# A change to a kernel

A Trainium2 kernel in raw Bass. Each change is traced through the code before it is run; then its result is given, and at the end why.

## The inputs

From the reference program:

~~~python
kernel_name = 'mk_decoder_postln_d2_seqx_r8_2e2f58'
~~~

The reference program's inputs, by name, type and shape:

~~~text
x: float32 [16, 128, 128]
ctx_1024: float32 [16, 120, 128]
mask_Bx1xSxS2_ik1: int32 [16, 1, 128, 120]
L0_attn_W_in: float32 [128, 512]
L0_attn_conv_w: float32 [256, 4]
L0_attn_conv_b: float32 [256]
L0_attn_W_x: float32 [256, 32]
L0_attn_W_dt: float32 [16, 256]
L0_attn_b_dt: float32 [256]
L0_attn_A_log: float32 [256, 16]
L0_attn_D: float32 [256]
L0_attn_W_out: float32 [256, 128]
L0_xattn_Wq: float32 [128, 128]
L0_xattn_bq: float32 [128]
L0_xattn_Wk: float32 [128, 128]
L0_xattn_bk: float32 [128]
L0_xattn_Wv: float32 [128, 128]
L0_xattn_bv: float32 [128]
L0_xattn_Wo: float32 [128, 128]
L0_xattn_bo: float32 [128]
L0_ffn_phi_w: float32 [2048, 128]
L0_ffn_phi_b: float32 [2048]
L0_ffn_expert_w: float32 [64, 128, 128]
L0_ffn_expert_b: float32 [64, 128]
L1_attn_past_kv: float32 [16, 8, 8]
L1_attn_W_qkv: float32 [128, 384]
L1_attn_gn_weight: float32 [16]
L1_attn_gn_bias: float32 [16]
L1_xattn_Wq: float32 [128, 128]
L1_xattn_bq: float32 [128]
L1_xattn_Wk: float32 [128, 128]
L1_xattn_bk: float32 [128]
L1_xattn_Wv: float32 [128, 128]
L1_xattn_bv: float32 [128]
L1_xattn_Wo: float32 [128, 128]
L1_xattn_bo: float32 [128]
L1_ffn_W_fc: float32 [512, 128]
L1_ffn_b_fc: float32 [512]
L1_ffn_A_fc: float32 [16, 128]
L1_ffn_B_fc: float32 [512, 16]
L1_ffn_W_proj: float32 [128, 512]
L1_ffn_b_proj: float32 [128]
L1_ffn_A_proj: float32 [16, 512]
L1_ffn_B_proj: float32 [128, 16]
~~~

## The kernel

This version passes the check below. Parts that the changes do not touch are left out, as marked.

~~~python
from contextlib import ExitStack
import numpy as np
import concourse.bass as bass
from concourse import mybir
from concourse.bass import ds
F32 = mybir.dt.float32
BF16 = mybir.dt.bfloat16
I32 = mybir.dt.int32
ALU = mybir.AluOpType
ACT = mybir.ActivationFunctionType
AX = mybir.AxisListType
NT, P, D = 16, 128, 128
NH, HD = 16, 8
SK = 120
# ... lines 15 to 21 left out
FF, R = 512, 16
FC = FF // P
# ... lines 24 to 27 left out
LN_MAMBA, LN_XA0, LN_MOE, LN_RET, LN_XA1, LN_FFN, LN_END = 0, 4, 20, 36, 52, 68, 72
OUT_DMAS = G
def build(nc, a, out):
    ctx = ExitStack()
    with ctx:
        def sb(name, shape, dt=F32):
            return ctx.enter_context(nc.sbuf_tensor(name, shape, dt))
# ... lines 35 to 37 left out
        arena = sb("arena", [P, NT * E])
        X = sb("X", [P, NT, D])
        slots = sb("slots", [P, 2, E])
        slotsT = sb("slotsT", [P, 2, EC_N, P])
        phiT = sb("phiT", [P, E])
        phib = sb("phib", [P, E], BF16)
        spare = sb("spare", [P, E])
        ident = sb("ident", [P, P])
        identb = sb("identb", [P, P], BF16)
        onesb = sb("onesb", [P, P], BF16)
        mean_w = sb("mean_w", [P, P])
        hmask = sb("hmask", [P, NH])
        selcol = sb("selcol", [P, NS])
        mhalf = sb("mhalf", [P, 16])
        xs = sb("xs", [P, 2, D])
        xr = sb("xr", [P, 2, D])
        xT = sb("xT", [P, 2, 256])
        lny = sb("lny", [P, 2, GT, D])
        lnst = sb("lnst", [P, 2, GT, 6])
        lnmv = sb("lnmv", [P, 2, GT, 2])
        lnve = sb("lnve", [P, 2, GT])
        lnrs = sb("lnrs", [P, 2, GT])
        wa = sb("wa", [P, 2, 4, D])
        ab = sb("ab", [P, 2, 3])
        abr = sb("abr", [P, 2, D])
        sel9 = sb("sel9", [P, 4 * (HD + 1)])
        sel8 = sb("sel8", [P, 4 * HD])
        sel4 = sb("sel4", [P, P])
        rC = sb("rC", [P, NT, PS])
# ... lines 67 to 72 stand in the diff
            v = arena[:, off[0]:off[0] + cols]
            off[0] += cols
            assert off[0] <= NT * E
            return v if dt == F32 else v.bitcast(dt)
        xconv = carve(NC * NT * P).rearrange("p (c n) -> p c n", c=NC)
        sz = carve(NC * NT * P).rearrange("p (c n) -> p c n", c=NC)
        dt_all = carve(NC * NT * P).rearrange("p (c n) -> p c n", c=NC)
        dtx_all = carve(NC * NT * P).rearrange("p (c n) -> p c n", c=NC)
        dA = carve(2 * 4 * GW).rearrange("p (b n) -> p b n", b=2)
        dBx = carve(2 * 4 * GW).rearrange("p (b n) -> p b n", b=2)
        hb = [dBx[:, 0, :], dBx[:, 1, :], spare[:, :], slotsT[:, 1, :, :].rearrange("p c n -> p (c n)")]
        Bb = slots
        Bs = carve(NT * P // 2, BF16)
        sel = carve(NS * P // 2, BF16).rearrange("p (n m) -> p n m", n=NS)
        w_in = carve(2 * DI)
        cwb = carve(DI * KC).rearrange("p (d k) -> p d k", k=KC)
        wk = carve(KC * DI).rearrange("p (k d) -> p k d", k=KC)
        wx = carve(NC * P).rearrange("p (c n) -> p c n", c=NC)
        wdt = carve(DI)
        wout = carve(NC * D).rearrange("p (c n) -> p c n", c=NC)
        alog = carve(NC * NS).rearrange("p (c n) -> p c n", c=NC)
        Am = carve(NC * NS).rearrange("p (c n) -> p c n", c=NC)
        convb, bdt, Dv = carve(NC), carve(NC), carve(NC)
        xTp = carve(2 * GT * (P + KC - 1)).rearrange("p (b j n) -> p b j n", b=2, j=GT)
        xs4 = carve(2 * GW).rearrange("p (b j n) -> p b j n", b=2, j=GT)
        bres = spare[:, 0:GW]
        dtin = spare[:, GW:2 * GW]
        sp_l = dA[:, 0, :].rearrange("p (c n) -> p c n", c=4)[:, 0:2, :]
# ... lines 101 to 108 stand in the diff
        escale = carve(2).rearrange("p (b n) -> p b n", b=2)
        qT = carve(2 * P).rearrange("p (b n) -> p b n", b=2)
        kT = carve(2 * SK).rearrange("p (b n) -> p b n", b=2)
        kexp = carve(2 * NH * SK).rearrange("p (b h n) -> p b h n", b=2, h=NH)
        vaug = carve(2 * NH * 32).rearrange("p (b h n) -> p b h n", b=2, h=NH)
        poT = carve(2 * 4 * P).rearrange("p (b r n) -> p b r n", b=2, r=4)
        nmx = carve(2 * NH).rearrange("p (b h n) -> p b h n", b=2, n=1)
        sc = carve(2 * NH * SK).rearrange("p (b h n) -> p b h n", b=2, h=NH)
        pT = carve(2 * NH * P).rearrange("p (b h n) -> p b h n", b=2, h=NH)
        rden = carve(2 * NH).rearrange("p (b h n) -> p b h n", b=2, n=1)
        on = carve(2 * D).rearrange("p (b n) -> p b n", b=2)
        oT = carve(2 * D).rearrange("p (b n) -> p b n", b=2)
        wraw = carve(4 * D).rearrange("p (i n) -> p i n", i=4)
        top_attn = off[0]
        EC = arena[:, :].rearrange("p (t e) -> p t e", t=NT)
        xtl = slotsT[:, 0, :, :]
        xtlT = slotsT[:, 1, :, :]
        phir = slotsT[:, 0, :, :]
        lgc = slotsT[:, :, :, :].rearrange("p b c n -> p b (c n)")
# ... lines 128 to 155 left out
        wf1 = carve(FC * D).rearrange("p (c n) -> p c n", c=FC)
        wf2 = carve(FF)
        tq1 = carve(FF)
        tq2 = carve(FF)
        bfcr = carve(FC)
        bpr = carve(D)
        afc = carve(D)
        bfc = carve(FC * R).rearrange("p (c r) -> p c r", c=FC)
        apj = carve(FF)
        bpj = carve(R)
# ... lines 166 to 174 left out
        ld_eb, ld_ret, ld_xa1, ld_ffn = (sem(f"ld_{n}") for n in ("eb", "ret", "xa1", "ffn"))
# ... lines 176 to 181 left out
        lny_s, lnst_s, lnmv_s, lnve_s, lnrs_s, x_ready = (sem(n) for n in ("ln_y", "ln_stats", "ln_mv", "ln_ve", "ln_rstd", "x_ready"))
# ... lines 183 to 188 left out
        a_s, a_max, a_sub, a_exp, a_pt, a_ptc, a_pv, a_po, a_sel = (sem(f"a_{n}") for n in ("s", "max", "sub", "exp", "pt", "ptc", "pv", "po", "sel"))
        a_rden, a_on, a_ot, a_otc, a_out, a_flag, a_bvo, a_bias = (sem(f"a_{n}") for n in ("rden", "on", "ot", "otc", "out", "flag", "bvo", "bias"))
        e_xs, e_tr, e_xT, e_log, e_lgc, e_mxp, e_mxn, e_subD, e_subC, e_expD, e_expC = (sem(f"e_{n}") for n in ("xs", "tr", "xT", "log", "lgc", "mxp", "mxn", "subD", "subC", "expD", "expC"))
        e_sum, e_sumC, e_rD, e_rC, e_Dn, e_xt, e_pb, e_phi, e_fold, e_sum32 = (sem(f"e_{n}") for n in ("sum", "sumC", "rD", "rC", "Dn", "xt", "pb", "phi", "fold", "sum32"))
        y_xt, y_clip, y_mv, y_ve, y_tanh, y_tr, y_trc, y_mm, y_out = (sem(f"y_{n}") for n in ("xt", "clip", "mv", "ve", "tanh", "tr", "trc", "mm", "out"))
        c_np, c_nv, c_tr, c_ca, c_cv, c_y = (sem(f"c_{n}") for n in ("np", "nv", "tr", "ca", "cv", "y"))
        r_xs, r_xr, r_tr, r_xT, r_qkv, r_cr, r_qk, r_crc, r_v, r_qe, r_s, r_rd, r_pv, r_po, r_sel = (sem(f"r_{n}") for n in ("xs", "xr", "tr", "xT", "qkv", "cr", "qk", "crc", "v", "qe", "s", "rd", "pv", "po", "sel"))
        r_r, r_mv, r_m1, r_d, r_v2, r_m2, r_ve, r_rs, r_t1 = (sem(f"r_{n}") for n in ("r", "mv", "m1", "d", "v2", "m2", "ve", "rs", "t1"))
        f_w, f_wp, f_wt, f_wc, f_xs, f_tr, f_xT, f_h, f_g, f_o = (sem(f"f_{n}") for n in ("w", "wp", "wt", "wc", "xs", "tr", "xT", "h", "g", "o"))
# ... lines 198 to 213 left out
        def at(step, t):
            step(t // 2, t % 2)
        def steps(eng, step, first=-2, last=NT):
            for t in range(first, 2):
                at(step, t)
            with eng.Fori(1, NT // 2 - 2) as j:
                step(j, 0)
                step(j, 1)
            for t in range(NT - 4, last + 1):
                at(step, t)
# ... lines 224 to 232 left out
        def _(sp):
# ... lines 234 to 236 left out
                sp.dma_start(dst[:, :], a[name]).then_inc(ld_const, 16)
            sp.dma_start(sel4[0:4, :], a["c_sel4"]).then_inc(ld_const, 16)
            sp.dma_start(xs4[:, 1, :, :], xt[:, GT:2 * GT, :]).then_inc(ld_xs4[1], 16)
            for dst, name in ((convb, "L0_attn_conv_b"), (bdt, "L0_attn_b_dt"), (Dv, "L0_attn_D")):
                sp.dma_start(dst, a[name].rearrange("(c p) -> p c", p=P), allow_slow_non_contiguous=True).then_inc(ld_mamba, 16)
            sp.dma_start(alog, a["L0_attn_A_log"].rearrange("(c p) n -> p c n", p=P)).then_inc(ld_mamba, 16)
            sp.dma_start(wout, a["L0_attn_W_out"].rearrange("(c p) n -> p c n", p=P)).then_inc(ld_mamba, 16)
            sp.dma_start(wdt[0:R, :], a["L0_attn_W_dt"]).then_inc(ld_mamba, 16)
            sp.wait_ge(set_w, 1)
            wxr = a["L0_attn_W_x"].rearrange("(c p) n -> p c n", p=P)
            for q in range(4):
                sp.dma_start(wx[:, :, 32 * q:32 * q + NS],
                             wxr[:, :, (0 if q == 0 else NS):(NS if q == 0 else 2 * NS)]).then_inc(ld_mamba, 16)
            sp.dma_start(X[:, :, :], xt).then_inc(ld_x, 16)
            for g in range(2, G):
                sp.wait_ge(m_tr, g - 1)
                sp.dma_start(xs4[:, g % 2, :, :], xt[:, GT * g:GT * g + GT, :]).then_inc(ld_xs4[g % 2], 16)
            for i, n in enumerate(("Wq", "Wk", "Wv", "Wo")):
                sp.dma_start(wa[:, 0, i, :], a["L0_xattn_" + n]).then_inc(ld_attn, 16)
            for lay in range(2):
# ... lines 257 to 263 stand in the diff
                    if not (num(u) and u < 2):
                        sp.wait_ge(a_tr, u - 1)
                    sp.dma_start(ctxb[0:SK, par, :], tile(a["ctx_1024"].rearrange("t s d -> s t d"), t)).then_inc(ld_ctx[par], 16)
                    if lay == 0:
                        if not (num(t) and t < 2):
                            sp.wait_ge(a_mb, t - 1)
                        sp.dma_start(maskb[:, par, :], tile(a["mask_Bx1xSxS2_ik1"].rearrange("t o q k -> q t (o k)"), t)).then_inc(ld_mask[par], 16)
                pairs(sp, NT, step)
            attn_loads(0)
            sp.wait_ge(e_log, 4 * NT)
            sp.dma_start(phiT[0:4, :].rearrange("p (c h) -> p c h", c=EC_N), a["L0_ffn_expert_b"].rearrange("(c n) h -> n c h", n=4)).then_inc(ld_eb, 16)
            sp.wait_ge(y_xt, 4)
            ewv = a["L0_ffn_expert_w"].rearrange("(b n) d h -> b d n h", b=4)
            for b in range(4):
                if b >= len(ring):
                    sp.wait_ge(y_mm, b - len(ring) + 1)
                sp.dma_start(ring[b % len(ring)], ewv[b]).then_inc(ld_ew[b], 16)
            sp.wait_ge(c_np, (max(off_ret, off_attn) + E - 1) // E)
            sp.wait_ge(c_nv, (max(off_ret, off_attn) + E - 1) // E)
            sp.wait_ge(c_tr, 4 * 3)
            sp.dma_start(decay, a["c_decay"]).then_inc(ld_ret, 16)
            sp.dma_start(wqkv, a["L1_attn_W_qkv"]).then_inc(ld_ret, 16)
            sp.dma_start(kvl, a["L1_attn_past_kv"].rearrange("h d e -> (h d) e")).then_inc(ld_ret, 16)
            sp.dma_start(gnw, a["L1_attn_gn_weight"].partition_broadcast(P)).then_inc(ld_ret, 16)
            sp.dma_start(gnb, a["L1_attn_gn_bias"].partition_broadcast(P)).then_inc(ld_ret, 16)
            sp.wait_ge(c_np, NT)
            sp.wait_ge(c_nv, NT)
            sp.dma_start(wf1, a["L1_ffn_W_fc"].rearrange("(c p) d -> p c d", p=P)).then_inc(ld_ffn, 16)
            sp.dma_start(wf2, a["L1_ffn_W_proj"]).then_inc(ld_ffn, 16)
            sp.dma_start(bfcr, a["L1_ffn_b_fc"].rearrange("(c p) -> p c", p=P), allow_slow_non_contiguous=True).then_inc(ld_ffn, 16)
            sp.dma_start(bpr, a["L1_ffn_b_proj"].partition_broadcast(P)).then_inc(ld_ffn, 16)
            sp.dma_start(afc[0:R, :], a["L1_ffn_A_fc"]).then_inc(ld_ffn, 16)
# ... lines 296 to 302 stand in the diff
                sp.wait_ge(x_ready, LN_FFN + g + 1)
                sp.dma_start(ot[:, GT * g:GT * g + GT, :], X[:, GT * g:GT * g + GT, :]).then_inc(stored, 16)
            sp.wait_ge(stored, 16 * OUT_DMAS)
        @block.gpsimd
        def _(pool):
            def ln_rstd(e, par, k):
                pool.wait_ge(lnmv_s, e + 1)
                pool.sem_inc(passed_pool, 1)
                pool.tensor_scalar(lnve[:, par, 0:k], lnmv[:, par, 0:k, 1], LN_EPS, None, ALU.add).then_inc(lnve_s, 1)
                pool.wait_ge(lnve_s, e + 1)
                pool.tensor_tensor(lnrs[:, par, 0:k], lnve[:, par, 0:k], mhalf[:, 0:k], ALU.pow).then_inc(lnrs_s, 1)
            pool.memset(mhalf[:, :], -0.5)
            pool.memset(mean_w[:, :], 1.0 / P)
            pool.memset(onesb[:, :], 1.0).then_inc(set_p, 1)
            pool.wait_ge(set_p, 1)
            def scan_reset(g, k):
                kk = 8 * g + k
                pool.wait_ge(m_dA, kk + 1)
                v = dA[:, k % 2, :].rearrange("p (s n) -> p s n", n=P)[:, :, 0:1]
                pool.memset(v, 0.0).then_inc(m_dz, 1)
            def times_B(g, q):
# ... lines 324 to 327 left out
                pool.tensor_tensor(hb[(2 * q + 1) % 4].rearrange("p (s n) -> p s n", s=4), Bb[:, q % 2, :].rearrange("p (s n) -> p s n", s=4),
                                   mid(dtx_all[:, 1, ds(GW * g, GW)], 4), ALU.mult).then_inc(m_dBp, 1)
# ... lines 330 to 339 left out
            def attention(lay, ln0):
                def stage(t, par):
# ... lines 342 to 345 left out
                def step(j, par):
                    t = 2 * j + par
                    u = NT * lay + t
                    if num(t) and t == -2:
                        stage(0, 0)
                    if num(t) and t == 0:
                        pool.wait_ge(a_bias, lay + 1)
                    if ok(t + 3):
                        stage(t + 3, 1 - par)
# ... lines 355 to 358 left out
                    if ok(t + 2):
# ... lines 360 to 362 left out
                        pool.tensor_tensor(kexp[:, par, :, :], mid(kT[:, par, :], NH), bc(hmask[:, :].unsqueeze(2), SK),
                                           ALU.mult).then_inc(a_kexp, 1)
# ... lines 365 to 368 left out
            pool.wait_ge(x_ready, LN_XA0)
            xa0 = attention(0, LN_XA0)
            steps(pool, xa0, last=NT - 1)
            def dispatch(j, par):
# ... lines 373 to 377 left out
                if ok(t):
                    pool.wait_ge(e_rD, t + 1)
                    v = slots[:, par, :].rearrange("p (n s) -> p n s", s=PS)
                    pool.tensor_tensor(v, v, bc(rD[:, par, :].unsqueeze(2), PS), ALU.mult).then_inc(e_Dn, 1)
# ... lines 382 to 389 left out
            at(xa0, NT)
            pool.wait_ge(x_ready, LN_MOE)
            steps(pool, dispatch, first=0)
            for b in range(4):
# ... lines 394 to 397 left out
                pool.tensor_scalar(bnm[:, k], mv[:, :, 0], -1.0, None, ALU.mult).then_inc(y_ve, 1)
# ... lines 399 to 401 left out
                pool.tensor_tensor(bof[:, k], bnm[:, k], brs[:, k], ALU.mult).then_inc(y_ve, 1)
            pool.wait_ge(e_rC, NT)
            def combine(j, par):
                t = 2 * j + par
                if ok(t + 2):
# ... lines 407 to 412 left out
                    pool.tensor_tensor(dst[:, 0:NP, :], v[:, 0:NP, :], mid(tile(rC, t + 2), NP), ALU.mult).then_inc(c_np, 1)
                if ok(t):
                    ln_rstd(LN_MOE + t, par, 1)
            steps(pool, combine, last=NT - 2)
            pool.wait_ge(ld_ret, 16 * 5)
            def stage(t, par):
# ... lines 419 to 421 left out
            def retention(j, par):
                t = 2 * j + par
                if num(t) and t == -2:
                    stage(0, 0)
                if ok(t + 3):
                    stage(t + 3, 1 - par)
# ... lines 428 to 434 left out
                if ok(t + 2):
# ... lines 436 to 438 left out
                    pool.tensor_tensor(qexp[:, par, :, :], mid(qkT[:, par, 0:P], NH), bc(hmask[:, :].unsqueeze(2), P),
                                       ALU.mult).then_inc(r_qe, 1)
# ... lines 441 to 443 left out
            pool.wait_ge(x_ready, LN_MOE + 3)
# ... lines 445 to 448 left out
            pool.wait_ge(x_ready, LN_RET)
# ... lines 450 to 453 left out
            steps(pool, retention, first=2, last=NT - 2)
            xa1 = attention(1, LN_XA1)
            pool.wait_ge(x_ready, LN_RET + 3)
            pool.wait_ge(r_tr, NT)
            pool.wait_ge(r_rd, 2 * NT)
            at(xa1, -2)
            at(retention, NT - 1)
            at(xa1, -1)
            at(retention, NT)
            at(retention, NT + 1)
            pool.wait_ge(x_ready, LN_XA1)
            steps(pool, xa1, first=0, last=NT - 2)
# ... lines 466 to 471 left out
            pool.wait_ge(x_ready, LN_XA1 + GT)
            pool.wait_ge(ld_ffn, 16 * 8)
            stage_group(0, 0)
            at(xa1, NT - 1)
            pool.wait_ge(x_ready, LN_XA1 + 2 * GT)
            stage_group(1, 1)
            at(xa1, NT)
            pool.wait_ge(x_ready, LN_FFN)
# ... lines 480 to 484 left out
        def _(act):
# ... lines 486 to 502 left out
            def steps_soft(g):
# ... lines 504 to 506 left out
                act.copy(dtin[0:R, :], bank[0:R, 7, :]).then_inc(m_dtin, 1)
# ... lines 508 to 551 left out
            def attention(lay, ln0):
# ... lines 553 to 561 left out
                def probsT(u, par, r):
# ... lines 563 to 565 left out
                    act.copy(pT[0:SK, par, 4 * r:4 * r + 4, :], bank[0:SK, 6 + r % 2, :].rearrange("p (h n) -> p h n", h=4)).then_inc(a_ptc, 1)
                def step(j, par):
                    t = 2 * j + par
                    u = NT * lay + t
                    if ok(t + 2):
# ... lines 571 to 573 left out
                        act.copy(xT[:, par, 0:P + SK], bank[:, 1, 0:P + SK]).then_inc(a_xT, 1)
                    if ok(t + 2):
# ... lines 576 to 580 left out
                        A(kT[:, par, :], bank[:, 0, P:P + SK], ACT.Identity, bias=ab[:, lay, 1:2]).then_inc(a_qk, 1)
# ... lines 582 to 591 left out
                        probsT(u, par, 1)
                        probsT(u, par, 2)
                        probsT(u, par, 3)
                    if ok(t + 1):
                        probs(u + 1, 1 - par, 1)
                    if ok(t):
                        act.wait_ge(a_pv, u + 1)
                        if not (num(u) and u < 2):
                            act.wait_ge(a_sel, u - 1)
                        act.copy(poT[:, par, :, :], bank[:, 6, :].rearrange("p (r n) -> p r n", r=4)).then_inc(a_po, 1)
                return step
            act.wait_ge(ld_attn, 16 * 12)
            act.wait_ge(x_ready, LN_XA0)
            act.dma_start(phir, a["L0_ffn_phi_w"].rearrange("(c p) d -> p c d", p=P)).then_inc(ld_moe, 16)
            for i, n in enumerate(("Wq", "Wk", "Wv", "Wo")):
                act.dma_start(wraw[:, i, :], a["L1_xattn_" + n]).then_inc(ld_xa1, 16)
            act.wait_ge(set_w, 2)
            pb_row = a["L0_ffn_phi_b"].rearrange("(o n) -> o n", o=1)
            for row in (0, 64, 96):
# ... lines 611 to 622 stand in the diff
                    act.wait_ge(e_tr, t - 1)
                    act.sem_inc(passed_act, 1)
                act.copy(xs[:, par, :], tile(X, t)).then_inc(e_xs, 1)
            def dispatch(j, par):
                t = 2 * j + par
                if num(t) and t == -2:
                    stage(0, 0)
                if ok(t + 2):
                    act.wait_ge(e_tr, t + 3)
                    if not (num(t) and t < 0):
                        act.wait_ge(e_log, 4 * t + 4)
                    act.copy(xT[:, par, 0:P], bank[:, 3, 0:P]).then_inc(e_xT, 1)
                if ok(t + 3):
                    stage(t + 3, 1 - par)
                if ok(t + 2):
                    if not (num(t) and t < 0):
                        act.wait_ge(e_subD, t + 1)
                        act.wait_ge(e_subC, t + 1)
                    for b in range(4):
# ... lines 642 to 649 left out
            act.wait_ge(x_ready, LN_XA0 + 3)
            at(dispatch, -2)
            at(xa0, NT - 1)
            at(dispatch, -1)
            at(xa0, NT)
            act.wait_ge(x_ready, LN_MOE)
            steps(act, dispatch, first=0)
# ... lines 657 to 676 left out
            steps(act, combine, last=NT - 2)
# ... lines 678 to 691 left out
                    if not (num(t) and t < 0):
                        act.wait_ge(r_s, 2 * t + 2)
                        act.wait_ge(r_qe, t + 1)
                        act.wait_ge(r_cr, t + 1)
                    act.copy(qkT[:, par, :], bank[:, 0, 0:2 * P]).then_inc(r_qk, 1)
                if ok(t):
                    act.wait_ge(r_pv, t + 1)
                    if not (num(t) and t < 2):
                        act.wait_ge(r_sel, t - 1)
                    act.copy(rpo[:, par, :, :], bank[:, 6, :].rearrange("p (r n) -> p r n", r=4)).then_inc(r_po, 1)
            at(retention, -2)
            at(combine, NT - 1)
            at(retention, -1)
            at(combine, NT)
            steps(act, retention, first=0, last=NT - 2)
            act.preload_act_table_set("exp_and_others")
            xa1 = attention(1, LN_XA1)
            act.wait_ge(r_rd, 2 * NT)
            at(xa1, -2)
# ... lines 711 to 716 stand in the diff
            act.copy(bT[0:R, FF:FF + D], bank[0:R, 7, 0:D]).then_inc(f_wc, 1)
            act.wait_ge(f_wt, 3)
# ... lines 719 to 726 stand in the diff
                if not (num(g) and g < 2):
                    act.wait_ge(f_h, 4 * (g - 1))
                act.copy(fxT[:, par, :], bank[:, 0, :]).then_inc(f_xT, 1)
                for c in range(FC):
                    act.wait_ge(f_h, 4 * g + c + 1)
                    if c == 0 and not (num(g) and g < 2):
                        act.wait_ge(f_o, g - 1)
                    A(hT[:, par, c, :], bank[:, 2 + c, :], ACT.Gelu, bias=bfcr[:, c:c + 1]).then_inc(f_g, 1)
            step(0, 0)
            at(xa1, NT - 1)
            step(0, 1)
            at(xa1, NT)
            with act.Fori(1, G // 2) as j:
                step(j, 0)
                step(j, 1)
        @block.vector
        def _(dve):
            TT, TS, STT, RED = dve.tensor_tensor, dve.tensor_scalar, dve.scalar_tensor_tensor, dve.tensor_reduce
            def ln_stats(e, par, acc, res, k):
# ... lines 746 to 756 left out
            def ln_norm(e, par, t, k):
                dve.wait_ge(lnrs_s, e + 1)
                for i in range(k):
                    ins = TS(tile(X, t + i), lny[:, par, i, :], lnmv[:, par, i, 0:1], lnrs[:, par, i:i + 1], ALU.subtract, ALU.mult)
                ins.then_inc(x_ready, 1)
# ... lines 762 to 764 left out
            for k in range(KC):
                ins = TT(wk[:, k, :], w_in[:, 0:DI], cwb[:, :, k], ALU.mult)
# ... lines 767 to 771 left out
            for g in range(G):
# ... lines 773 to 783 left out
                for c in range(NC):
                    ins = TS(sp_r[:, c, :], bank[:, 5 + c, :], bdt[:, c:c + 1], 0.0, ALU.add, ALU.max)
# ... lines 786 to 790 left out
                TT(dtx_all[:, :, gw], dt_all[:, :, gw], xconv[:, :, gw], ALU.mult).then_inc(m_dtx, 1)
            dve.wait_ge(m_A, 1)
            TS(Am, Am, -1.0, None, ALU.mult).then_inc(m_A, 1)
            dve.wait_ge(m_dtx, G)
            def times_B(g, q):
# ... lines 796 to 799 left out
                TT(hb[2 * q % 4].rearrange("p (s n) -> p s n", s=4), Bb[:, q % 2, :].rearrange("p (s n) -> p s n", s=4),
                   mid(dtx_all[:, 0, ds(GW * g, GW)], 4), ALU.mult).then_inc(m_dBx, 1)
            def scan(g, q, c):
# ... lines 803 to 806 left out
                dve.tensor_tensor_scan(h, dA[:, c, :], h, 0.0, ALU.mult, ALU.add).then_inc(m_h, 1)
            def gate(g, c):
# ... lines 809 to 812 left out
                STT(yTm[:, c, :], xconv[:, c, ds(GW * g, GW)], Dv[:, c:c + 1], bank[:, 4 + c, :], ALU.mult, ALU.add).then_inc(m_y, 1)
                dve.wait_ge(m_y, n + 1)
                TT(yTm[:, c, :], yTm[:, c, :], sz[:, c, ds(GW * g, GW)], ALU.mult).then_inc(m_y, 1)
# ... lines 816 to 837 left out
            def attention(lay, ln0):
                def mask_bias(j, par, t):
# ... lines 840 to 843 left out
                    TS(mflag[:, par, :], maskb[:, par, :], 0.0, None, ALU.is_equal).then_inc(a_flag, 1)
                    dve.wait_ge(a_flag, 2 * t + 1)
                    TS(mbias[:, par, :], mflag[:, par, :], MASKED, None, ALU.mult).then_inc(a_mb, 1)
                    RED(allm[:, par, :], mflag[:, par, :], AX.X, ALU.min).then_inc(a_flag, 1)
                    dve.wait_ge(a_flag, 2 * t + 2)
                    TS(escale[:, par, :], allm[:, par, :], -(HD ** -0.5), HD ** -0.5, ALU.mult, ALU.add).then_inc(a_esc, 1)
                def shift(u, par, hf):
# ... lines 851 to 853 left out
                    s = bank[:, 2 + 2 * hf:4 + 2 * hf, 0:4 * SK].rearrange("p b (h n) -> p b h n", h=4)
# ... lines 855 to 857 left out
                    TT(sc[:, par, 8 * hf:8 * hf + 8, :].rearrange("p (b h) n -> p b h n", b=2), s,
                       m.to_broadcast([P, 2, 4, SK]), ALU.subtract).then_inc(a_sub, 1)
                dve.memset(vaug[:, :, :, HD + 1:32], 0.0)
                dve.memset(vaug[:, :, :, HD:HD + 1], 1.0)
                def step(j, par):
# ... lines 863 to 866 left out
                    if ok(t - 1):
# ... lines 868 to 873 left out
                        TT(on[:, 1 - par, :].rearrange("p (h n) -> p h n", h=NH), o[:, :, 0:HD], bc(rden[:, 1 - par, :, :], HD), ALU.mult).then_inc(a_on, 1)
                    if ok(t + 1):
                        shift(u + 1, 1 - par, 1)
                    if ok(t - 2):
                        ln_norm(ln0 + t - 2, par, t - 2, 1)
                    if ok(t - 1):
                        dve.wait_ge(a_out, u)
                        dve.wait_ge(a_xr, u)
                        ln_stats(ln0 + t - 1, 1 - par, bank[:, 1, 0:D], xr[:, 1 - par, :], 1)
                    if ok(t + 2):
                        if lay == 0:
                            mask_bias(j + 1, par, t + 2)
                        dve.wait_ge(a_qk, u + 3)
                        if not (num(u) and u < 0):
                            dve.wait_ge(a_pv, u + 1)
                        dve.tensor_copy(vaug[0:SK, par, :, 0:HD], bank[0:SK, 0, 256:384].rearrange("p (h n) -> p h n", h=NH)).then_inc(a_v, 1)
                return step
            def output_bias(lay):
                dve.wait_ge(a_bvo, lay + 1)
                TT(abr[:, lay, :], abr[:, lay, :], bank[:, 7, 0:D], ALU.add).then_inc(a_bias, 1)
            dve.wait_ge(ld_attn, 16 * 12)
            dve.memset(slots[:, 0, :], 0.0).then_inc(set_w, 1)
# ... lines 896 to 901 stand in the diff
            TT(slots[:, 1, :], slots[:, 0, :], phib[:, :], ALU.subtract).then_inc(e_pb, 1)
            dve.wait_ge(e_pb, 2)
            dve.tensor_copy(phib[64:128, :], slots[64:128, 1, :]).then_inc(e_pb, 1)
# ... lines 905 to 911 stand in the diff
                lg = lgc[:, 1 - par, :].rearrange("p (n s) -> p n s", s=PS)
                if ok(t + 1):
                    dve.wait_ge(e_lgc, 4 * (t + 1) + 4)
                    if not (num(t) and t < 1):
                        dve.wait_ge(e_rC, t)
                    RED(mxp[:, 1 - par, :], lg.rearrange("p n s -> p s n"), AX.X, ALU.max).then_inc(e_mxp, 1)
                if ok(t):
                    dve.wait_ge(e_expD, t + 1)
                    RED(mxn[:, par, :], slots[:, par, :].rearrange("p (n s) -> p n s", s=PS), AX.X, ALU.add).then_inc(e_sum, 1)
                    dve.wait_ge(e_sum, t + 1)
                    dve.reciprocal(rD[:, par, :], mxn[:, par, :]).then_inc(e_rD, 1)
                if ok(t + 1):
                    if not (num(t) and t < 1):
                        dve.wait_ge(e_rD, t)
                    RED(mxn[:, 1 - par, :], lg, AX.X, ALU.max).then_inc(e_mxn, 1)
                    dve.wait_ge(e_mxn, t + 2)
                    if not (num(t) and t < 1):
                        dve.wait_ge(e_xt, t)
                    TT(slots[:, 1 - par, :].rearrange("p (n s) -> p n s", s=PS), lg, bc(mxn[:, 1 - par, :].unsqueeze(2), PS), ALU.subtract).then_inc(e_subD, 1)
                if ok(t):
# ... lines 932 to 934 left out
                    dve.reciprocal(tile(rC, t), mxp[:, par, :]).then_inc(e_rC, 1)
            at(dispatch, -1)
            at(xa0, NT)
            ln_norm(LN_XA0 + NT - 1, 1, NT - 1, 1)
            steps(dve, dispatch, first=0)
            bst = lny[:, :, :, :].rearrange("p b j n -> p (b j n)")[:, 0:EC_N * 6].rearrange("p (c n) -> p c n", n=6)
            for b in range(4):
                dve.wait_ge(y_xt, b + 1)
                TS(xtl[:, 4 * b:4 * b + 4, :], bank[:, 4 + b, :].rearrange("p (c n) -> p c n", n=D), -33000.0, 65000.0, ALU.max, ALU.min).then_inc(y_clip, 1)
# ... lines 944 to 955 left out
            def combine(j, par):
                t = 2 * j + par
                if ok(t + 2):
# ... lines 959 to 964 left out
                    TT(dst[:, NP:NE, :], v[:, NP:NE, :], mid(tile(rC, t + 2), NE - NP), ALU.mult).then_inc(c_nv, 1)
# ... lines 966 to 976 left out
            steps(dve, combine, last=NT - 2)
            dve.wait_ge(ld_ret, 16 * 5)
            STT(kvbd.rearrange("p (h e) -> p h e", e=HD), mid(kvl, NH), float(NH * HD), bc(hmask[:, :].unsqueeze(2), HD), ALU.mult, ALU.mult).then_inc(set_v, 1)
            dve.memset(vpad[:, :, :, HD:32], 0.0)
            def decayed(t, par, hf):
# ... lines 982 to 984 left out
                TT(rd[:, par, 8 * hf:8 * hf + 8, :].rearrange("p (b h) n -> p b (h n)", b=2), bank[:, 2 + 2 * hf:4 + 2 * hf, :],
                   decay[:, 8 * hf:8 * hf + 8, :].rearrange("p (b h) n -> p b (h n)", b=2), ALU.mult).then_inc(r_rd, 1)
            def retention(j, par):
# ... lines 988 to 998 left out
                if ok(t - 2):
                    dve.wait_ge(r_rs, t - 1)
                    TS(gt1[:, par, :], gr[:, par, :], gsc[:, par, 0:1], gsc[:, par, 3:4], ALU.subtract, ALU.mult).then_inc(r_t1, 1)
                    dve.wait_ge(r_t1, 2 * t - 3)
                    TT(gt2[:, par, :].rearrange("p (h e) -> p h e", e=HD), gt1[:, par, :].rearrange("p (h e) -> p h e", e=HD),
                       bc(gnw.unsqueeze(2), HD), ALU.mult).then_inc(r_t1, 1)
# ... lines 1005 to 1009 left out
                if ok(t - 1):
# ... lines 1011 to 1015 left out
                    TS(gmv[:, q, 0:1], gsc[:, q, 1:2], gsc[:, q, 1:2], gmv[:, q, 1:2], ALU.mult, ALU.add).then_inc(r_v2, 1)
# ... lines 1017 to 1022 left out
                    dve.tensor_copy(vpad[:, par, :, 0:HD], bank[:, 0, 2 * P:3 * P].rearrange("p (h n) -> p h n", h=NH)).then_inc(r_v, 1)
                if ok(t - 1):
                    dve.wait_ge(r_m2, t)
                    TS(gsc[:, q, 2:3], bank[:, 7, P + 1:P + 2], LN_EPS, None, ALU.add).then_inc(r_ve, 1)
                if ok(t - 2):
                    ln_norm(LN_RET + t - 2, par, t - 2, 1)
            at(retention, -2)
            at(combine, NT - 1)
            at(retention, -1)
            at(combine, NT)
            at(retention, 0)
            dve.wait_ge(ld_ffn, 16 * 8)
            RED(amx[:, 0:1], wf1.rearrange("p c n -> p (c n)"), AX.X, ALU.max, apply_absolute_value=True)
            RED(amx[:, 1:2], wf2, AX.X, ALU.max, apply_absolute_value=True).then_inc(f_w, 1)
            steps(dve, retention, first=1, last=NT - 2)
            xa1 = attention(1, LN_XA1)
            at(xa1, -2)
            dve.wait_ge(f_w, 2)
            TS(amx[:, 4:6], amx[:, 2:4], 1.0 / QMAX, None, ALU.mult).then_inc(f_wp, 1)
# ... lines 1042 to 1049 stand in the diff
                dve.wait_ge(f_wp, n + 2)
                TS(tq, tq, -QMAX - 1.0, amx[:, 4 + i:5 + i], ALU.max, ALU.mult).then_inc(f_wp, 1)
                dve.wait_ge(f_wp, n + 3)
# ... lines 1053 to 1064 stand in the diff
            ln_norm(LN_XA1 + NT - 1, 1, NT - 1, 1)
            def step(j, par):
                g = 2 * j + par
                if not (num(g) and g == 0):
                    ln_norm(LN_FFN + g - 1, 1 - par, GT * (g - 1), GT)
                dve.wait_ge(f_o, g + 1)
                dve.wait_ge(f_xs, 2 * g + 2)
                ln_stats(LN_FFN + g, par, bank[:, 6 + par, :].rearrange("p (j n) -> p j n", j=GT), fr4[:, par, :, :], GT)
            pairs(dve, G, step)
            ln_norm(LN_FFN + G - 1, 1, GT * (G - 1), GT)
        @block.tensor
        def _(pe):
            MM = pe.matmul
            I = ident[:, :]
            def transpose_x(g):
                par = g % 2
                pe.wait_ge(ld_xs4[par], 16 * (g // 2 + 1))
                if g >= 1:
                    pe.wait_ge(m_xT, g)
# ... lines 1084 to 1101 left out
            def steps_and_B(g):
# ... lines 1103 to 1112 left out
                for c in range(NC):
                    MM(bank[:, 5 + c, :], wdt[0:R, P * c:P * c + P], dtin[0:R, :], start=True, stop=True).then_inc(m_dtp, 1)
# ... lines 1115 to 1164 left out
            def attention(lay, ln0):
                wq, wkk, wv, wo = (wa[:, lay, i, :] for i in range(4))
                def scores(u, par, hf):
# ... lines 1168 to 1173 left out
                    for b in (2 * hf, 2 * hf + 1):
                        ins = MM(bank[:, 2 + b, 0:4 * SK], qT[:, par, :], kexp[:, par, 4 * b:4 * b + 4, :], start=True, stop=(lay == 1))
                        if lay == 0:
                            ins = MM(bank[:, 2 + b, 0:4 * SK].rearrange("p (h n) -> p h n", h=4), identb[:, :], mid(mbias[:, par, :], 4), start=False, stop=True)
                    ins.then_inc(a_s, 1)
                def probs_T(u, par, r):
                    if r % 2 == 0:
                        pe.wait_ge(a_exp, 2 * u + r // 2 + 1)
                    if r == 0 and not (num(u) and u == 0):
                        pe.wait_ge(a_po, u)
                    if r > 0 and not (num(u) and u == 0 and r == 1):
                        pe.wait_ge(a_ptc, 4 * u + r - 1)
                    for i in range(4):
                        ins = pe.transpose(bank[0:SK, 6 + r % 2, P * i:P * i + P], sc[:, par, 4 * r + i, :], I)
                    ins.then_inc(a_pt, 1)
                def step(j, par):
# ... lines 1190 to 1196 left out
                    if ok(t + 2):
                        pe.transpose(bank[:, 1, 0:P], xs[:, par, :], I)
                        pe.transpose(bank[:, 1, P:P + SK], ctxb[0:SK, par, :], ident[0:SK, 0:SK]).then_inc(a_tr, 1)
                    if ok(t + 1):
                        scores(u + 1, 1 - par, 0)
                    if ok(t + 2):
# ... lines 1203 to 1207 left out
                        MM(bank[:, 0, P:P + SK], wkk, xT[:, par, P:P + SK], start=True, stop=True)
                        MM(bank[0:SK, 0, 256:384], xT[:, par, P:P + SK], wv, start=True, stop=True).then_inc(a_qkv, 1)
                    if ok(t - 1):
                        pe.wait_ge(a_po, u)
# ... lines 1212 to 1223 left out
                    if ok(t - 1):
                        pe.wait_ge(a_otc, u)
                        MM(bank[:, 1, 0:D], oT[:, 1 - par, :], wo, start=True, stop=True).then_inc(a_out, 1)
                    if ok(t):
                        probs_T(u, par, 2)
                        probs_T(u, par, 3)
                        pe.wait_ge(a_v, u + 1)
                        for r in range(4):
                            if r in (0, 3):
                                pe.wait_ge(a_ptc, 4 * u + (3 if r == 0 else 4))
                            for i in range(4):
                                ins = MM(bank[32 * i:32 * i + 32, 6, P * r:P * r + P], vaug[0:SK, par, 4 * r + i, :], pT[0:SK, par, 4 * r + i, :],
                                         start=True, stop=True, skip_group_check=True)
                        ins.then_inc(a_pv, 1)
                return step
            pe.wait_ge(ld_attn, 16 * 12)
            def output_bias(lay):
                MM(bank[:, 7, 0:D], ab[:, lay, 2:3].to_broadcast([P, P]), wa[:, lay, 3, :], start=True, stop=True).then_inc(a_bvo, 1)
            pe.wait_ge(x_ready, LN_XA0)
# ... lines 1243 to 1249 stand in the diff
                ins = pe.transpose(bank[:, 6, P * i:P * i + P], wraw[:, i, :], I)
            ins.then_inc(set_w, 1)
            pe.wait_ge(set_w, 4)
            pe.wait_ge(a_bias, 1)
            output_bias(1)
            pe.wait_ge(ld_moe, 64)
            for b in range(4):
                if b == 1:
                    pe.wait_ge(a_bias, 2)
                if b >= 2:
                    pe.wait_ge(e_phi, b - 1)
# ... lines 1261 to 1266 stand in the diff
                t = 2 * j + par
                if ok(t + 2):
                    pe.wait_ge(e_xs, t + 3)
                    if not (num(t) and t < -1):
                        pe.wait_ge(e_xT, t + 2)
                    pe.transpose(bank[:, 3, 0:P], xs[:, par, :], I).then_inc(e_tr, 1)
                if ok(t - 1):
                    pe.wait_ge(e_Dn, t)
                    for c in range(EC_N):
                        ins = MM(bank[:, 4 + c // 4, P * (c % 4):P * (c % 4) + P], slots[:, 1 - par, P * c:P * c + P], tile(X, t - 1),
                                 start=(num(t) and t == 1 and c % 4 == 0), stop=(num(t) and t == NT), skip_group_check=True)
                        if num(t) and t == NT and c % 4 == 3:
                            ins.then_inc(y_xt, 1)
                    if not (num(t) and t == NT):
                        ins.then_inc(e_xt, 1)
                if ok(t + 2):
                    pe.wait_ge(e_xT, t + 3)
                    for b in range(4):
                        if b > 1 or not (num(t) and t < -1):
# ... lines 1286 to 1299 left out
            at(xa0, NT - 1)
            at(dispatch, -1)
            at(xa0, NT)
            pe.wait_ge(x_ready, LN_MOE)
            steps(pe, dispatch, first=0)
# ... lines 1305 to 1349 left out
            steps(pe, combine, last=NT - 2)
            pe.wait_ge(ld_ret, 16 * 5)
            pe.wait_ge(set_v, 2)
            def scores(t, par, hf):
                if hf == 0:
                    pe.wait_ge(r_qe, t + 1)
                if not (num(t) and t == 0):
                    pe.wait_ge(r_rd, 2 * (t - 1) + hf + 1)
# ... lines 1358 to 1360 left out
            def retention(j, par):
# ... lines 1362 to 1391 left out
                if ok(t):
                    pe.wait_ge(r_v, t + 1)
                    pe.wait_ge(r_rd, 2 * t + 2)
# ... lines 1395 to 1399 left out
                                     start=True, stop=True, skip_group_check=True)
                    ins.then_inc(r_pv, 1)
                if ok(t - 1):
                    pe.wait_ge(r_v2, t)
                    MM(bank[:, 7, P + 1:P + 2], mean_w[:, :], gmv[:, 1 - par, 0:1], start=True, stop=True).then_inc(r_m2, 1)
            pe.wait_ge(c_ca, 2 * NT)
            pe.wait_ge(c_cv, 2 * NT)
            at(retention, -2)
            at(combine, NT - 1)
            pe.wait_ge(lny_s, LN_RET)
            at(retention, -1)
            at(combine, NT)
            steps(pe, retention, first=0, last=NT - 2)
            xa1 = attention(1, LN_XA1)
            pe.wait_ge(r_xT, NT)
            pe.wait_ge(r_qk, NT)
            pe.wait_ge(r_v, NT)
            at(xa1, -2)
            at(retention, NT - 1)
# ... lines 1419 to 1424 stand in the diff
            ins.then_inc(f_wt, 1)
            MM(bank[0:R, 7, 0:D], bpj, I, start=True, stop=True).then_inc(f_wt, 1)
            pe.wait_ge(f_wc, 2)
            for c in range(FC):
                MM(bank[:, 6, P * c:P * c + P], wf1[:, c, :], I, start=True, stop=False)
                ins = MM(bank[:, 6, P * c:P * c + P], afc[0:R, :], bT[0:R, P * c:P * c + P], start=False, stop=True)
            ins.then_inc(f_wt, 1)
            for c in range(FC):
                MM(bank[:, 7, P * c:P * c + P], wf2[:, P * c:P * c + P], I, start=True, stop=False)
# ... lines 1434 to 1440 stand in the diff
                    pe.wait_ge(f_xT, g)
                for j in range(GT):
                    ins = pe.transpose(bank[:, 0, P * j:P * j + P], fs4[:, par, j, :], I)
                ins.then_inc(f_tr, 1)
                pe.wait_ge(f_xT, g + 1)
                for c in range(FC):
                    if not (num(g) and g == 0):
                        pe.wait_ge(f_g, 4 * (g - 1) + c + 1)
                    MM(bank[:, 2 + c, :], w1T[:, P * c:P * c + P], fxT[:, par, :], start=True, stop=True).then_inc(f_h, 1)
            def down(g, par):
                pe.wait_ge(f_g, 4 * g + 4)
                if not (num(g) and g < 2):
                    pe.wait_ge(lny_s, LN_FFN + g - 1)
                for j in range(GT):
                    for c in range(FC):
                        ins = MM(bank[:, 6 + par, P * j:P * j + P], hT[:, par, c, P * j:P * j + P], w2T[:, c, :], start=(c == 0), stop=(c == FC - 1))
                ins.then_inc(f_o, 1)
            pe.wait_ge(a_qk, 2 * NT)
            pe.wait_ge(a_v, 2 * NT)
            pe.wait_ge(a_sub, 4 * NT)
            up(0, 0)
            at(xa1, NT - 1)
            up(1, 1)
            at(xa1, NT)
# ... lines 1465 to 1499 left out
~~~

## The check

Each version is built for the chip and then run in the instruction-level simulator with its race detector on. The run must end, and the outputs must be finite and agree with the reference within bounds. A version can fail by a data race, a semaphore race, a deadlock, NaN or inf, wrong values, a read of memory that it has not written, or a refusal by the build. The simulator fills memory that was never written with NaN and refuses most reads of bytes that still belong to an earlier tile. The race detector takes semaphore waits and drains, with what follows from them, as order. Queue order serves between TensorE's matmuls and transposes, except in the row-tile case below; on another engine it does not order a compute instruction's write after an earlier compute instruction's read, whatever the distance. It also counts as data races, when nothing orders them, two engines on one PSUM bank and 32-partition quadrant, reads included; two matmuls from different row tiles of one tiling mode into one bank and quadrant; and two Pool instructions in which different Q7 cores both read or both write the same 16 partitions, the cores being counted from each operand's start partition. A wait on an engine's compute instruction covers its earlier compute instructions. Most reads of SBUF or PSUM bytes last written under another tensor's name are refused, padding included.

## Change 1, to the kernel above

~~~diff
--- before.py
+++ after.py
@@ -67,6 +67,8 @@
         mxn = sb("mxn", [P, 2, NE])
         mxp = sb("mxp", [P, 2, PS])
         rD = sb("rD", [P, 2, NE])
+        ctxb = sb("ctxb", [P, 2, P])
+        maskb = sb("maskb", [P, 2, SK], I32)
         sm = sb("sm", [P, 96 + 4])
         off = [0]
         def carve(cols, dt=F32):
@@ -101,8 +103,6 @@
         sp_r = dA[:, 1, :].rearrange("p (c n) -> p c n", c=4)[:, 0:2, :]
         yTm = slotsT[:, 0, 0:2 * GT, :].rearrange("p (c j) n -> p c (j n)", c=NC)
         off[0] = 0
-        ctxb = carve(2 * P).rearrange("p (b n) -> p b n", b=2)
-        maskb = carve(2 * SK).rearrange("p (b n) -> p b n", b=2).bitcast(I32)
         mbias = carve(SK, BF16).rearrange("p (b n) -> p b n", b=2)
         mflag = carve(2 * SK).rearrange("p (b n) -> p b n", b=2)
         allm = carve(2).rearrange("p (b n) -> p b n", b=2)
@@ -257,7 +257,6 @@
                 for i, n in enumerate(("bq", "bk", "bv")):
                     sp.dma_start(ab[:, lay, i:i + 1], a[f"L{lay}_xattn_{n}"].rearrange("(p o) -> p o", o=1)).then_inc(ld_attn, 16)
                 sp.dma_start(abr[:, lay, :], a[f"L{lay}_xattn_bo"].partition_broadcast(P)).then_inc(ld_attn, 16)
-            sp.wait_ge(x_ready, LN_XA0)
             def attn_loads(lay):
                 def step(j, par):
                     t, u = 2 * j + par, NT * lay + 2 * j + par
@@ -296,7 +295,6 @@
             sp.dma_start(bfc, a["L1_ffn_B_fc"].rearrange("(c p) r -> p c r", p=P)).then_inc(ld_ffn, 16)
             sp.dma_start(apj[0:R, :], a["L1_ffn_A_proj"]).then_inc(ld_ffn, 16)
             sp.dma_start(bpj, a["L1_ffn_B_proj"]).then_inc(ld_ffn, 16)
-            sp.wait_ge(r_rd, 2 * NT)
             attn_loads(1)
             ot = out.rearrange("t p d -> p t d")
             for g in range(G):
@@ -611,12 +609,12 @@
                 act.dma_start(slots[row:row + 1, 0, :], pb_row).then_inc(ld_moe, 16)
             xa0 = attention(0, LN_XA0)
             at(xa0, -2)
-            at(xa0, -1)
             act.wait_ge(set_w, 3)
             act.copy(wa[:, 1, :, :], bank[:, 6, :].rearrange("p (i n) -> p i n", i=4)).then_inc(set_w, 1)
             for b in range(4):
                 act.wait_ge(set_w, 5 + b)
                 act.copy(phiT[:, 512 * b:512 * b + 512], bank[:, 6 + b % 2, :]).then_inc(e_phi, 1)
+            at(xa0, -1)
             steps(act, xa0, first=0, last=NT - 2)
             def stage(t, par):
                 if not (num(t) and t < 2):
@@ -711,6 +709,9 @@
             at(retention, NT - 1)
             at(xa1, -1)
             at(retention, NT)
+            act.wait_ge(x_ready, LN_XA1)
+            at(xa1, 0)
+            at(xa1, 1)
             act.wait_ge(f_wt, 1)
             act.copy(bT[0:R, 0:FF], bank[0:R, 6, :]).then_inc(f_wc, 1)
             act.wait_ge(f_wt, 2)
@@ -719,8 +720,7 @@
             act.copy(w1T, bank[:, 6, :]).then_inc(f_wc, 1)
             act.wait_ge(f_wt, 4)
             act.copy(w2T, bank[:, 7, :].rearrange("p (c n) -> p c n", c=FC)).then_inc(f_wc, 1)
-            act.wait_ge(x_ready, LN_XA1)
-            steps(act, xa1, first=0, last=NT - 2)
+            steps(act, xa1, first=2, last=NT - 2)
             def step(j, par):
                 g = 2 * j + par
                 act.wait_ge(f_tr, g + 1)
@@ -896,6 +896,7 @@
             xa0 = attention(0, LN_XA0)
             output_bias(0)
             at(xa0, -2)
+            output_bias(1)
             dve.wait_ge(ld_moe, 64)
             dve.tensor_copy(phib[:, :], slots[:, 0, :]).then_inc(e_pb, 1)
             dve.wait_ge(e_pb, 1)
@@ -905,7 +906,6 @@
             dve.wait_ge(e_pb, 3)
             TT(phib[96:128, :], slots[96:128, 1, :], phib[96:128, :], ALU.subtract).then_inc(e_pb, 1)
             at(xa0, -1)
-            output_bias(1)
             steps(dve, xa0, first=0, last=NT - 1)
             def dispatch(j, par):
                 t = 2 * j + par
@@ -1042,8 +1042,8 @@
             dve.wait_ge(f_wp, 1)
             dve.reciprocal(amx[:, 6:8], amx[:, 4:6]).then_inc(f_wp, 1)
             dve.wait_ge(f_wp, 2)
-            n = 2
-            for i, (w, tq) in enumerate(((wf1.rearrange("p c n -> p (c n)"), tq1), (wf2, tq2))):
+            def fake_quant(i, w, tq):
+                n = 2 + 5 * i
                 TS(tq, w, amx[:, 6 + i:7 + i], ROUND, ALU.mult, ALU.add).then_inc(f_wp, 1)
                 dve.wait_ge(f_wp, n + 1)
                 TS(tq, tq, ROUND, QMAX, ALU.subtract, ALU.min).then_inc(f_wp, 1)
@@ -1053,12 +1053,13 @@
                 TT(tq, tq, w, ALU.subtract).then_inc(f_wp, 1)
                 dve.wait_ge(f_wp, n + 4)
                 TT(w, w, tq, ALU.add).then_inc(f_wp, 1)
-                n += 5
-            TS(afc[0:R, :], afc[0:R, :], 2.0, None, ALU.mult)
-            TS(apj[0:R, :], apj[0:R, :], 2.0, None, ALU.mult).then_inc(f_wp, 1)
+            fake_quant(0, wf1.rearrange("p c n -> p (c n)"), tq1)
             at(retention, NT - 1)
             dve.wait_ge(r_pv, NT)
             at(xa1, -1)
+            fake_quant(1, wf2, tq2)
+            TS(afc[0:R, :], afc[0:R, :], 2.0, None, ALU.mult)
+            TS(apj[0:R, :], apj[0:R, :], 2.0, None, ALU.mult).then_inc(f_wp, 1)
             at(retention, NT)
             at(retention, NT + 1)
             steps(dve, xa1, first=0)
@@ -1243,7 +1244,6 @@
             output_bias(0)
             xa0 = attention(0, LN_XA0)
             at(xa0, -2)
-            at(xa0, -1)
             pe.wait_ge(ld_xa1, 64)
             pe.wait_ge(set_w, 2)
             for i in range(4):
@@ -1261,6 +1261,7 @@
                 for i in range(4):
                     ins = pe.transpose(bank[:, 6 + b % 2, P * i:P * i + P], phir[:, 4 * b + i, :], I)
                 ins.then_inc(set_w, 1)
+            at(xa0, -1)
             pe.wait_ge(e_phi, 4)
             steps(pe, xa0, first=0, last=NT - 2)
             def dispatch(j, par):
@@ -1419,6 +1420,9 @@
             at(xa1, -1)
             at(retention, NT)
             pe.wait_ge(r_ve, NT)
+            at(xa1, 0)
+            at(xa1, 1)
+            pe.wait_ge(a_po, NT + 2)
             pe.wait_ge(f_wp, 13)
             for c in range(FC):
                 ins = MM(bank[0:R, 6, P * c:P * c + P], bfc[:, c, :], I, start=True, stop=True)
@@ -1434,7 +1438,7 @@
                 ins = MM(bank[:, 7, P * c:P * c + P], apj[0:R, P * c:P * c + P], bT[0:R, FF:FF + D], start=False, stop=True)
             ins.then_inc(f_wt, 1)
             pe.wait_ge(f_wc, 4)
-            steps(pe, xa1, first=0, last=NT - 2)
+            steps(pe, xa1, first=2, last=NT - 2)
             def up(g, par):
                 pe.wait_ge(f_xs, 2 * g + 1)
                 if not (num(g) and g == 0):
~~~

### Trace

1. The diff, in order.
 - New tensors: `ctxb` [P, 2, P] fp32 and `maskb` [P, 2, SK] I32, outside the arena.
 - The two arena carves with those names go, so later attention carves shift down by 2*128 + 2*120 = 496 columns.
 - SP loses `wait_ge(x_ready, LN_XA0)` before `attn_loads(0)` and `wait_ge(r_rd, 2 * NT)` before `attn_loads(1)`.
 - ACT runs `at(xa0, -1)` after the `wa` and `phiT` copies (banks 6 and 7).
 - ACT runs `at(xa1, 0)` and `at(xa1, 1)` before the four `f_wc` copies; the loop starts at 2.
 - DVE runs `output_bias(1)` before the `ld_moe` wait.
 - DVE splits fake quantisation into two calls around `at(xa1, -1)`; the last `f_wp` increment follows the second.
 - PE runs `at(xa0, -1)` after the phi transposes.
 - PE runs xa1 steps 0 and 1 before the FFN weight work, with a new `pe.wait_ge(a_po, NT + 2)`.

2. New operands. `ctxb` and `maskb` are SBUF destinations of `sp.dma_start`. `ctxb[0:SK, par, :]` is written over 120 partitions and PE reads `ctxb[0:SK, par, :]`, so no unwritten row is read. `maskb[:, par, :]` is read by DVE `TS(mflag...)` as I32, the same dtype as the former bitcast. Names and rows close.

3. Removed SP waits. Question: did they guard anything besides arena reuse? The only destinations in `attn_loads` are `ctxb` and `maskb`, which now alias nothing. Slot reuse for u = 2 is `sp.wait_ge(a_tr, 1)`, for u = 16 `a_tr >= 15`, the transpose of u = 14 in the same parity. The mask for t = 2 waits `a_mb >= 1`. The last `mflag` read of `maskb` slot 0 precedes `a_mb` through `a_flag`. Both slots stay guarded.

4. Layer-0 reorder. PE: step -2, `set_w` 2, transposes, `set_w` 4, `a_bias` 1, `output_bias(1)`, `ld_moe` 64, b = 0, then b = 1 waits `a_bias >= 2`. DVE now gives that second `a_bias` right after `at(xa0, -2)`, needing only `a_bvo >= 2`. ACT: step -2, `set_w` 3, the `wa` copy gives 4, then `set_w` 5 to 8 and `e_phi` 1 to 4. PE b = 2 waits `e_phi` 1, b = 3 waits `e_phi` 2. No wait there needs step -1, so no cycle. Step -1 on PE writes banks 0, 1 and the score banks 2 to 5 for u = 0, clear of banks 6 and 7. `pe.wait_ge(e_phi, 4)` still precedes step 0, which uses bank 6.

5. Fake quantisation counts. `n = 2 + 5 * i` gives 2 and 7. Start 2, five increments to 7, five to 12, the `apj` doubling to 13. PE still waits `f_wp` 13. `dve.wait_ge(f_wp, n + 1)` on the second call is 8, reached by its own first TS. Counts close.

6. Is there a cycle around xa1 steps 0 and 1? PE reaches `f_wp` 13 only after steps 0 and 1. DVE produces 13 before `at(retention, NT)` and needs `r_pv` NT and its step -1 inputs; PE issues xa1 -1 and retention NT before step 0. ACT does its steps 0 and 1 before `f_wt` 1, in the same order as PE. `a_po` for u = 16 and 17 reaches NT + 2 = 18 from ACT step 1, before any `f_wt` wait. DVE in step 2 may wait for PE step 2, which needs `f_wc` 4 from ACT; ACT needs `f_wt` only. No cycle in the printed lines.

7. Banks 6 and 7 at the FFN preparation. After `a_po` 18 bank 6 has been read by ACT. Bank 7's r = 3 transposes were read before `a_ptc` reached 4u + 4, which PE waited before its r = 3 matmuls. The selection matmuls and DVE's read of `o` are in left-out lines; the output matmul of u = 16 is in step 1 itself, into bank 1. The next output belongs to step 2, behind `f_wc` 4.

8. Arena shift. `off[0] = 0` is followed by attention carves now 496 columns lower. Retention, FFN and ring offsets stand partly in left-out lines. `top_attn` shrinks with them, and offsets derived from it follow. `c_np`/`c_nv` wait values use `max(off_ret, off_attn)`. No overlap can be shown from the print.

9. Space. The total is close to the limit, so it is added in bytes per partition. E: four phi copies of 512 columns and 16 transposes give E = 2048 and EC_N = 16. GT = G = 4. Expert bias is viewed with n = 4 over 16 chunks, so NE = 64 and PS = 32. NS is taken as 16.
 - arena 16*2048*4 = 131072; X 8192: 139264.
 - slots 16384, slotsT 16384: 172032.
 - phiT 8192, phib 4096, spare 8192: 192512.
 - ident 512, identb 256, onesb 256, mean_w 512: 194048.
 - hmask 64, selcol 64, mhalf 64: 194240.
 - xs 1024, xr 1024, xT 2048: 198336.
 - lny 4096, lnst 192, lnmv 64, lnve 32, lnrs 32: 202752.
 - wa 4096, ab 24, abr 1024: 207896.
 - sel9 144, sel8 128, sel4 512: 208680.
 - rC 16*32*4 = 2048, mxn 512, mxp 256, rD 512: 212008.
 - sm 400: 212408.

10. The limit. The Trainium skill's SBUF page gives 224 KiB active less 16 KiB of DMA-descriptor scratch, about 208 KiB: 229376 - 16384 = 212992. The kernel before the change stands at 212408, with 584 bytes left. The change adds 1024 for `ctxb` and 2*120*4 = 960 for `maskb`: 214392, which is 1400 over.

11. Does anything give the bytes back? The arena is declared `sb("arena", [P, NT * E])` and keeps its full 131072 whatever the carves total. No other tensor shrinks. An NS smaller than 16 would save at most 64 bytes in `selcol`, not 1400. Lines 35 to 37 are left out; further tensors there could only raise the sum. The sum therefore exceeds the limit unless the scratch reserve is smaller than stated.

12. Weighing. Semaphore counts, slot reuse and bank order close where printed. The one fault found is the allocation of 214392 bytes against 212992, and it is met first, when the build places the tensors, on every schedule. The residual doubt is the "about" in the 208 KiB. The forecast is that the build refuses the kernel for lack of SBUF space.

Verdict before the run: the build refuses it (chance of passing: 23 in 100).

### Result

The version was refused by the build.

~~~text
AssertionError: ran out of SBUF while allocating tensor ctxb (dt.float32[128, 2, 128]); need 1024B, have 800B (base=228544, top=229344)
  line 1501, in kernel: build(nc, aps, out)
  line 70, in build: ctxb = sb("ctxb", [P, 2, P])
  line 34, in sb: return ctx.enter_context(nc.sbuf_tensor(name, shape, dt))
~~~

## Trying a fix

Steps 9 to 11 found this: `ctxb` needs 1024B where 800B remain between base 228544 and top 229344, with `maskb` and `sm` still to come. `rC`'s 512 columns hold the needed 496 and are idle during both load windows; starting the attention carves at 496 keeps the arena layout.

~~~diff
--- before.py
+++ after.py
@@ -68,6 +68,7 @@
         mxp = sb("mxp", [P, 2, PS])
         rD = sb("rD", [P, 2, NE])
-        ctxb = sb("ctxb", [P, 2, P])
-        maskb = sb("maskb", [P, 2, SK], I32)
+        rcflat = rC[:, :, :].rearrange("p t s -> p (t s)")
+        ctxb = rcflat[:, 0:2 * P].rearrange("p (b n) -> p b n", b=2)
+        maskb = rcflat[:, 2 * P:2 * P + 2 * SK].rearrange("p (b n) -> p b n", b=2).bitcast(I32)
         sm = sb("sm", [P, 96 + 4])
         off = [0]
@@ -103,5 +104,5 @@
         sp_r = dA[:, 1, :].rearrange("p (c n) -> p c n", c=4)[:, 0:2, :]
         yTm = slotsT[:, 0, 0:2 * GT, :].rearrange("p (c j) n -> p c (j n)", c=NC)
-        off[0] = 0
+        off[0] = 2 * P + 2 * SK
         mbias = carve(SK, BF16).rearrange("p (b n) -> p b n", b=2)
         mflag = carve(2 * SK).rearrange("p (b n) -> p b n", b=2)
~~~

The allocation total returns to that of the passing kernel. DVE first writes `rC` in dispatch step 0, after its waits on `a_qk` and `a_flag` cover the layer-0 reads; SP waits `c_np` and `c_nv` NT, past combine's `rC` reads, before the layer-1 loads. The risks are a left-out use of `rC` and a fault in the reordered steps that the build error hid. Passing is more likely than not. Chance of passing: 69 in 100.

The patched version passed the check.

The run confirms that `rC` can hold both buffers in the simulator and that the reordered steps pass there; the version was not run on a chip. The first hunk cures the fault and keeps the early loads. The second, `off[0] = 2 * P + 2 * SK`, adds no space: it gives up the lowered carves, leaves the first 496 arena columns unused by the attention carves, and was not tested alone. Two claims rest partly on left-out lines, so they were guesses there: that `rC` is idle in both load windows, and that `a_qk` covers the layer-0 reads.

## Why change 1 failed

The rule comes from the message: an SBUF tensor must fit between the allocator's running base and the top. Before the change the two buffers were carved from `arena`, declared as `sb("arena", [P, NT * E])`. Its size is paid whatever is carved, so the carves cost nothing extra and removing them returned nothing. The deciding sum is the bytes of every tensor with its own `sb` call.

On a chip. The build refuses this version, so no program exists and nothing reaches a chip.

The trace in hindsight. The forecast was right. Steps 9 to 11 decided it: the tensor sum, the two added tensors, and the fixed arena.

Step 10's "with 584 bytes left" is false: 800 bytes minus 400 for `sm` leave at most 400. Its "1400 over", which step 11 repeats, is false too: 1984 - 400 gives at least 1584. Step 9's "212408" is low. Taking the 16384-byte scratch as the allocator's start, the base gives 228544 - 16384 = 212160 before `sm`, against 212008 in the trace. The missing 152 bytes are not itemised by the message. The "214392" of steps 10 and 12 is low by the same 152 bytes. Step 10's limit of 212992 is also 32 bytes too high on the same reckoning: the message puts the top at 229344, not 229376, which gives 212960.

Step 9 took NS as 16 by guess. Steps 7 and 8 leaned on left-out lines. The build error tested none of the ordering steps. The pass of the patched version supports steps 4 to 7, whose lines it keeps. It does not test step 8, because it starts the attention carves at column 496 and so undoes the shift.

To carry over. When buffers move out of a fixed-size arena into tensors of their own, add their full bytes to the total, since the arena gives none back while its declared size stands. Where they do not fit, one cure is to place them in a tensor already allocated whose lifetime does not overlap theirs.
